# A change to a kernel

A Trainium2 kernel in raw Bass. Each change is traced through the code before it is run; then its result is given, and at the end why.

## The inputs

From the reference program:

~~~python
kernel_name = 'mk_early_fusion_d1_tok_img768_r4_377022'
~~~

The reference program's inputs, by name, type and shape:

~~~text
x: float32 [32, 3, 64, 64]
txt: float32 [32, 32, 192]
L0_tok_gamma: float32 [3840]
L0_tok_beta: float32 [3840]
L0_tok_W: float32 [3840, 192]
L0_tok_b: float32 [192]
L0_attn_w_qkv: float32 [192, 576]
L0_attn_w_proj: float32 [192, 192]
L0_attn_b_proj: float32 [192]
L0_attn_temperature: float32 [12, 1, 1]
L0_ffn_b2: float32 [192]
L0_ffn_W1: int32 [768, 192]
L0_ffn_b1: int32 [768]
L0_ffn_W2: int32 [192, 768]
L0_ffn_gelu_lut: int32 [64]
~~~

## The kernel

This version passes the check below. Parts that the changes do not touch are left out, as marked.

~~~python
import struct
from contextlib import ExitStack
import concourse.bass as bass
from concourse import mybir
ALU = mybir.AluOpType
ACT = mybir.ActivationFunctionType
AX = mybir.AxisListType
F32 = mybir.dt.float32
BF16 = mybir.dt.bfloat16
I32 = mybir.dt.int32
ds = bass.ds
P = 128
NB = 32
NTOK = 48
NPATCH = 4
E = 192
EC = 96
C2 = E // EC
T = NTOK // 4
TT = NPATCH
NROW = NB * NTOK
PIX = 16
WIN = PIX + 2
CH = 3
ROWS = CH * WIN
NXM = 6
NA = WIN // NXM
KC = WIN * NXM
NCH = NA * CH
# ... lines 30 to 33 left out
PATCH_DIM = PIX * PIX * 15
SHIFTS = ((0, 0), (0, -1), (0, 1), (-1, 0), (1, 0))
NS = len(SHIFTS)
ORDER = (0, 1, 2, 3, 4)
ALL, FIRST, REST = range(6), range(3), range(3, 6)
SP_WEIGHTS = ((0, ALL), (2, ALL), (3, REST), (4, ALL))
ACT_WEIGHTS = ((1, ALL), (3, FIRST))
HEADS = 12
D = 16
PAIRS = HEADS // 2
KPAD = 64
SCALE = D ** -0.5
NI = NB // 2
EPS = 1e-5
F = 768
FC = F // P
SIGN = (1, 3, 5)
LUT = 64
GT = 4
NG = T // GT
NORM_ACT = 3
NGT = GT * P
MAGIC = 1.5 * 2.0 ** 23
S_IN = 0.02
M1 = 0.02 * 0.01 / 0.05
# ... lines 59 to 66 stand in the diff
TEXT_AFTER = (0, 0, 0, 8)
TEXT_EARLY = 6
TOGETHER = ((0, 1), (2,), (3,))
BIAS_BETWEEN = ((4, 5, 6, 7), (8, 9), (10, 11))
Y_BANKS = (0, 1, 3, 7, 0, 1)
B_QT = 2
# ... lines 73 to 78 stand in the diff
def exists(i):
    return 0 <= i < NI
def placement(s, xm):
    oy, ox = SHIFTS[s]
    a0 = 0 if xm - 1 - ox >= 0 else 1
    x0 = NXM * a0 + xm - 1 - ox
    return x0, a0, (PIX - 1 - x0) // NXM + 1, NXM * (1 + oy) + xm
def bits(value):
    return struct.unpack("<I", struct.pack("<f", value))[0] >> 16
def two_counts(first, second):
    return struct.unpack("<f", struct.pack("<I", bits(second) << 16 | bits(first)))[0]
def build(nc, x, txt, gamma, beta, w_tok, b_tok, w_qkv, w_proj, b_proj, temp, b2, w1, b1, w2, lut, out):
    with ExitStack() as ctx:
        def sb(name, shape, dt=F32):
            return ctx.enter_context(nc.sbuf_tensor(name, shape, dt))
        def sem(name):
            return ctx.enter_context(nc.semaphore(name))
        ps = ctx.enter_context(nc.psum_tensor("ps", [P, 8, 512], F32))
        psb = ps[:, :, :].bitcast(BF16)
        ident = sb("ident", [P, P])
        identb = sb("identb", [P, P], BF16)
        ones = sb("ones", [P, P])
        onesb = sb("onesb", [P, 2, P], BF16)
        zcol = sb("zcol", [P, ROWS])
        place = sb("place", [WIN, NPL])
# ... lines 104 to 114 left out
        warm = sb("warm", [P, 1])
# ... lines 116 to 136 left out
        var1 = sb("var1", [P, T])
        less_mean = sb("less_mean", [P, T])
        text_off = sb("text_off", [P, T])
        rstd = sb("rstd", [P, T])
        hnt_mem = sb("hnt_mem", [P, C2 * NB * KPAD])
        hnt = hnt_mem[0:EC, :].rearrange("p (c n) -> p c n", c=C2)
        wqkv = sb("wqkv", [EC, C2, 3 * E])
        wp = sb("wp", [EC, C2, E])
        bp = sb("bp", [P, E])
        q_ab = sb("q_ab", [P, 2, 4 * NTOK + KPAD - NTOK])
        q_c = sb("q_c", [P, 2, 2 * NTOK + KPAD - NTOK])
        vb = sb("vb", [P, 2, 2, 2, PAIRS, 2, D])
# ... lines 149 to 151 left out
        pt = wa_mem[:, 0:at_sm].rearrange("p (b j m k) -> p b j m k", b=2, j=PAIRS, m=2)
# ... lines 153 to 156 left out
        pr = xs_mem[:, 0:4 * HEADS * KPAD].rearrange("p (b n k) -> p b n k", b=4, n=HEADS)
        rs = sb("rs", [P, 2, HEADS])
        aot = xc_mem[0:EC, 0:C2 * NROW].rearrange("p (c n) -> p c n", c=C2)
# ... lines 160 to 172 left out
        b1i = sb("b1i", [P, FC], I32)
        b1f = sb("b1f", [P, FC])
        tfast = sb("tfast", [P, FC])
        afast = sb("afast", [P, FC])
        tall = sb("tall", [P, FC, LUT])
        w1i = sb("w1i", [P, FC, E], I32)
        w1b = sb("w1b", [P, FC, E], BF16)
        w1t = sb("w1t", [EC, C2, FC, P], BF16)
        w2i = sb("w2i", [EC, C2, F], I32)
        w2b = sb("w2b", [EC, C2, F], BF16)
        w2t = sb("w2t", [P, FC, E], BF16)
# ... lines 184 to 196 left out
        qt = sb("qt", [EC, 2, C2, NGT], BF16)
        g = xs_mem[:, 0:FC * NGT].bitcast(BF16).rearrange("p (b n k) -> p b n k", b=2, n=FC)
        pool_step = sem("pool_step")
        dve_step = sem("dve_step")
# ... lines 201 to 209 left out
        dmask_ready = sem("dmask_ready")
        exp_table = sem("exp_table")
        sqrt_table = sem("sqrt_table")
# ... lines 213 to 250 left out
        q_ready = sem("q_ready")
        k_ready = sem("k_ready")
        v_ready = sem("v_ready")
        scores_ps = sem("scores_ps")
        masked = sem("masked")
# ... lines 256 to 262 left out
        pt_ready = sem("pt_ready")
        o_ps = sem("o_ps")
        aot_ready = sem("aot_ready")
# ... lines 266 to 268 left out
        wsum_bank = sem("wsum_bank")
# ... lines 270 to 275 left out
        ln2v = sem("ln2v")
# ... lines 277 to 297 left out
        def window(t):
            at = PIX * t - 1
            parts = {0: ((1, NXM - 1), (NXM, WIN - NXM)), TT - 1: ((0, WIN - NXM), (WIN - NXM, NXM - 1))}.get(t, ((0, WIN),))
            return [(d0, n, xs_rows[:, :, at + d0:at + d0 + n]) for d0, n in parts]
# ... lines 302 to 314 left out
        hnt_tok = hnt[:, :, :].rearrange("p c (b n) -> p c b n", n=KPAD)[:, :, :, 0:NTOK].rearrange(
# ... lines 316 to 328 left out
        def place_weights(eng, s, parts):
            eng.wait_ge(wa_zero[s], 1)
            for xm in parts:
                x0, a0, na, at = placement(s, xm)
                eng.dma_start(wa[at:at + NXM * (PIX - 1) + 1:NXM, s, CH * a0:CH * (a0 + na), :].rearrange("p (a c) e -> p a (c e)", c=CH),
                              w_rows[:, x0:PIX:NXM, s * CH:s * CH + CH, :].rearrange("y x c e -> y x (c e)")).then_inc(w_in[s], 16)
        def hnt_copy(act, t, n):
            act.wait_ge(hnt_ps, n + 1)
            nc.scalar.copy(hnt_tok[:, :, t], ps[0:EC, n % 3, 0:2 * P].rearrange("p (c b q) -> p c b q", c=2, q=4)).then_inc(hnt_ready, 1)
# ... lines 338 to 344 left out
        def normalize(t):
            nc.vector.tensor_scalar(hn[:, t], h[:, t], mv[:, t, 0:1], rstd[:, t:t + 1],
                                    ALU.subtract, ALU.mult).then_inc(hn_ready, 1)
        def turn(pe, t, n):
# ... lines 349 to 354 left out
            for c in range(C2):
                last = nc.tensor.transpose(ps[0:EC, n % 3, c * P:(c + 1) * P], hn[:, t, c * EC:(c + 1) * EC], ident[:, :])
            last.then_inc(hnt_ps, 1)
        block = ctx.enter_context(nc.Block())
        @block.sync
        def _(sp):
# ... lines 361 to 366 left out
            for a, b, at in ((0, E, 0), (E + P, 2 * E, E), (E, E + P, 2 * P), (2 * E, 3 * E, 2 * E)):
                sp.dma_start(wqkv[:, :, at:at + b - a],
                             w_qkv.rearrange("(c p) n -> p c n", p=EC)[:, :, a:b]).then_inc(wqkv_in, 16)
            sp.dma_start(tempb[:, :], temp.rearrange("h a b -> (a b h)").partition_broadcast(P)).then_inc(temp_in, 16)
            sp.dma_start(bp[:, :], b_proj.partition_broadcast(P)).then_inc(bp_in, 16)
            sp.dma_start(wp[:, :, :], w_proj.rearrange("(c p) n -> p c n", p=EC)).then_inc(wp_in, 16)
            sp.dma_start(lutb[:, :], lut.partition_broadcast(P)).then_inc(lut_in, 16)
            sp.dma_start(b1i[:, :], b1.rearrange("(p i) -> p i", i=FC)).then_inc(b1_in, 16)
            sp.dma_start(w1i[:, :, :], w1.rearrange("(p i) e -> p i e", i=FC)).then_inc(w1_in, 16)
            sp.dma_start(b2b[:, :], b2.partition_broadcast(P)).then_inc(b2_in, 16)
            sp.dma_start(w2i[:, :, :], w2.rearrange("(c p) n -> p c n", p=EC)).then_inc(w2_in, 16)
# ... lines 378 to 387 left out
        def _(pool):
# ... lines 389 to 408 left out
            gp.memset(onesb[:, 1], 2.0)
            gp.memset(onesb[:, 0], 1.0).then_inc(consts_ready, 1)
# ... lines 411 to 414 left out
            then(gp.affine_select(out=eye[:, :], in_=eye[:, :], compare_op=ALU.not_equal, fill=1.0,
                                  base=-KPAD, pattern=[[-1, NTOK]], channel_multiplier=1))
            gp.memset(q_ab[:, :, 4 * NTOK:], 0.0)
            gp.memset(q_c[:, :, 2 * NTOK:], 0.0).then_inc(pads_zero, 1)
            gp.iota(kidx[:, :], pattern=[[1, LUT]], base=0, channel_multiplier=0).then_inc(pads_zero, 1)
            gp.memset(vb[:, :, :, :, :, :, :], 0.0).then_inc(pads_zero, 1)
            gp.memset(hnt[:, :, :].rearrange("p c (b n) -> p c b n", n=KPAD)[:, :, :, NTOK:KPAD], 0.0).then_inc(pads_zero, 1)
            pool.wait_ge(gbp_ready, 1)
            for n, s in enumerate(ORDER):
                pool.wait_ge(w_in[s], 16 * 6)
                scale = gbp[:, 0, s, 0:CP].unsqueeze(2).broadcast_to([KC, CP, E])
                if n == 0:
                    gp.tensor_tensor(we[:, 0:CP], wa[:, s, 0:CP], scale, ALU.mult).then_inc(folded, 1)
                else:
                    if n >= 2:
                        pool.wait_ge(folded, n)
                    gp.tensor_tensor(scaled[:, :, :], wa[:, s, 0:CP], scale, ALU.mult).then_inc(scaled_ready, 1)
                    pool.wait_ge(scaled_ready, n)
                    pool.wait_ge(folded, n)
                    gp.tensor_tensor(we[:, 0:CP], we[:, 0:CP], scaled[:, :, :], ALU.add).then_inc(folded, 1)
            pool.wait_ge(temp_in, 16)
            then(gp.tensor_tensor(dheads[:, :], eye[:, :].unsqueeze(1).broadcast_to([P, HEADS, NTOK]),
                                  tempb[:, :].unsqueeze(2).broadcast_to([P, HEADS, NTOK]), ALU.mult))
            then(gp.tensor_scalar(dheads[:, :], dheads[:, :], -1.0, 1.0, ALU.mult, ALU.add))
# ... lines 439 to 447 stand in the diff
            def add_bias(t):
                if t >= TT:
                    pool.wait_ge(text_ready, t - TT + 1)
                else:
                    pool.wait_ge(hn_ready, t + 1)
                gp.tensor_tensor(h[:, t], h[:, t], bp[:, :], ALU.add).then_inc(h_bias, 1)
            pool.wait_ge(bp_in, 16)
            pool.wait_ge(var_ready, 1)
            gp.tensor_tensor(rstd_t[:, :], var_t[:, :], mhalf[:, 0:TT], ALU.pow).then_inc(rstd_ready, 1)
            pool.wait_ge(lnv_ready, 1)
            gp.tensor_tensor(rstd[:, TT:T], var1[:, TT:T], mhalf[:, 0:T - TT], ALU.pow).then_inc(text_scaled, 1)
            pool.wait_ge(text_scaled, 1)
            pool.wait_ge(text_mean, 1)
            gp.tensor_tensor(text_off[:, TT:T], less_mean[:, TT:T], rstd[:, TT:T], ALU.mult).then_inc(text_scaled, 1)
            for n, tiles in enumerate(TOGETHER):
                lo, hi = tiles[0], tiles[-1] + 1
                pool.wait_ge(lnv_ready, n + 2)
                gp.tensor_tensor(rstd[:, lo:hi], var1[:, lo:hi], mhalf[:, 0:hi - lo], ALU.pow).then_inc(lns_ready, 1)
                for t in BIAS_BETWEEN[n]:
                    add_bias(t)
            def shift(i, buf):
                pool.wait_ge(max_ready, i + 1)
                gp.tensor_tensor(sm[:, buf], sm[:, buf],
                                 mx[:, buf].unsqueeze(2).broadcast_to([P, HEADS, NTOK]),
                                 ALU.subtract).then_inc(shifted, 1)
            def divide(i, buf):
                pool.wait_ge(rs_ready, i + 1)
# ... lines 475 to 489 stand in the diff
                for t in range(GT * gi, GT * gi + GT):
                    gp.tensor_tensor(h[:, t], h[:, t], cb[:, :], ALU.add).then_inc(h2_bias, 1)
                pool.wait_ge(h2_bias, GT * (gi + 1))
            def add_residual(gi):
                for k in range(2):
                    pool.wait_ge(yo_scaled, 2 * gi + k + 1)
                    r = slice(GT * gi + 2 * k, GT * gi + 2 * k + 2)
                    gp.tensor_tensor(yo[:, r], yo[:, r], h[:, r], ALU.add).then_inc(y_ready, 1)
            add_constant(0)
            add_constant(1)
            add_constant(2)
            add_residual(0)
            add_residual(1)
            pool.wait_ge(y_last, 2)
            pool.wait_ge(y_ready, 4)
            pool.dma_start(out_txt[:, 3], yo[3:P:4, TT:T, :]).then_inc(out_pool, 16)
            pool.wait_ge(out_pool, 16)
        @block.scalar
        def _(act):
            a = nc.scalar
            act.dma_start(gb[:, 0], gamma.rearrange("(y k) -> y k", y=PIX)).then_inc(gb_in, 16)
            act.dma_start(gb[:, 1], beta.rearrange("(y k) -> y k", y=PIX)).then_inc(gb_in, 16)
            load_rows(act, 2)
            load_rows(act, 3)
# ... lines 514 to 516 left out
            a.activation(warm[:, :], zcol[:, 0:1], ACT.Exp).then_inc(exp_table, 1)
# ... lines 518 to 557 left out
            for t in range(TT, T):
                a.activation(hn[:, t], h[:, t], ACT.Identity, bias=text_off[:, t:t + 1], scale=rstd[:, t:t + 1]).then_inc(text_ready, 1)
            for n in range(T):
                hnt_copy(act, n + TT if n < T - TT else n - (T - TT), n)
            def w_copy(u):
                act.wait_ge(wt_ps, u + 1)
                bank = WT_BANKS[u % 2]
                if u < 2:
                    a.copy(w1t[:, :, 3 * u:3 * u + 3, :].rearrange("p c n k -> p n c k"),
                           psb[0:EC, bank, 0:6 * P].rearrange("p (n c k) -> p n c k", n=3, c=C2)).then_inc(wt_ready, 1)
                else:
                    a.mul(w2t[:, u % 2:FC:2, :], psb[:, bank, 0:3 * E].rearrange("p (n e) -> p n e", n=3),
                          0.5 if u % 2 in SIGN else 1.0).then_inc(wt_ready, 1)
            def q_copy(i):
                gp = i // 2 % 2
                act.wait_ge(proj_ps, i + 2)
                if later(i, 4):
                    act.wait_ge(scores_ps, i - 2)
                a.mul(q_ab[:, gp, 0:4 * NTOK], ps[:, B_QA, 0:4 * NTOK], SCALE).then_inc(q_ready, 1)
                a.mul(q_c[:, gp, 0:2 * NTOK], ps[:, B_QA, AT_C:AT_C + 2 * NTOK], SCALE).then_inc(q_ready, 1)
            def v_copy(i):
                act.wait_ge(pv_ps, i + 2)
                if later(i, 4):
                    act.wait_ge(o_ps, i - 2)
                for eo in range(2):
                    rows = slice(KPAD * eo, KPAD * eo + KPAD)
                    a.copy(vb[rows, i // 2 % 2, :, :, :, eo, 0:D].rearrange("p b m j d -> p (b m j) d"),
                           ps[rows, B_QA:B_QB + 1, AT_V:AT_V + E].rearrange("p b (n d) -> p b n d", d=D)).then_inc(v_ready, 1)
            def exp(i, buf):
                act.wait_ge(shifted, i + 1)
                if later(i, 4):
                    act.wait_ge(pt_ps, 2 * (i - 3))
                a.activation(pr[:, i % 4, :, 0:NTOK], sm[:, buf], ACT.Exp).then_inc(probs_ready, 1)
            def pt_copy(i, buf):
                if later(i, 2):
                    act.wait_ge(o_ps, i - 1)
                for n, (bank, pairs) in enumerate(((B_PT + 1, slice(4, PAIRS)), (B_PT, slice(0, 4)))):
                    act.wait_ge(pt_ps, 2 * i + n + 1)
                    count = pairs.stop - pairs.start
# ... lines 597 to 603 stand in the diff
            act.wait_ge(pads_zero, 5)
# ... lines 605 to 635 stand in the diff
                a.sqrt(rstd[:, GT * gi:GT * gi + GT], rstd[:, GT * gi:GT * gi + GT]).then_inc(ln2s, 1)
            def ln2_norm(gi):
                act.wait_ge(rq_ready, 2 * (gi + 1))
                if gi >= 2:
                    act.wait_ge(qb_ready, gi - 1)
                for k in range(NORM_ACT):
                    t = GT * gi + k
                    a.activation(qn[:, gi % 2, k], h[:, t], ACT.Identity, bias=bq[:, t:t + 1],
                                 scale=rq[:, t:t + 1]).then_inc(qn_ready, 1)
            def qt_copy(gi):
                act.wait_ge(qt_ps, gi + 1)
                if gi >= 2:
                    act.wait_ge(f1_ps, FC * (gi - 1))
                a.copy(qt[:, gi % 2], psb[0:EC, B_QT, :].rearrange("p (c k) -> p c k", c=2)).then_inc(qt_ready, 1)
            def signs(gi, chunks=SIGN):
                for n in chunks:
                    job = FC * gi + n
                    act.wait_ge(f1_ps, job + 1)
                    if gi >= 2:
                        act.wait_ge(f2_ps, 2 * (gi - 1))
                    with act.If(n_steps < 2):
                        a.activation(g[:, gi % 2, n, :], ps[:, HID_BANKS[job % len(HID_BANKS)], :], ACT.Sign,
                                     bias=afast[:, n:n + 1]).then_inc(g_act, 1)
            def scale_out(gi):
                for k in range(2):
# ... lines 661 to 670 left out
            signs(0, SIGN[:2])
            qt_copy(1)
            ln2_norm(2)
            signs(0, SIGN[2:])
# ... lines 675 to 680 left out
        def _(dve):
# ... lines 682 to 693 left out
            for rows, low, high, middle in ((slice(2, WIN - 2), 1.0, 4.0, 5.0), (slice(1, WIN - 1, PIX - 1), 1.0, 3.0, 4.0),
# ... lines 695 to 697 left out
                last = count[:, :, rows, WIN // 2 - 1:WIN // 2]
                if low:
                    v.memset(last, two_counts(high, low)).then_inc(count_ready, 1)
                else:
                    v.memset(last.bitcast(I32), bits(high)).then_inc(count_ready, 1)
            dve.wait_ge(gbw_zero, 1)
            for s, (oy, ox) in enumerate(SHIFTS):
                dve.wait_ge(gb_ps, ROW_SHIFTS.index(oy) + 1)
                v.tensor_copy(gbw[:, :, s, 1 + ox:1 + ox + PIX, :],
                              gb_bank(ROW_SHIFTS.index(oy))[:, :, :, s * CH:s * CH + CH]).then_inc(gbw_ready, 1)
# ... lines 708 to 755 left out
            v.tensor_scalar(var1[:, TT:T], mv[:, TT:T, 1], EPS, None, ALU.add).then_inc(lnv_ready, 1)
            def steps_of_table(part):
# ... lines 758 to 779 left out
                if part == 3:
                    then(v.tensor_scalar(tfast[:, :], b1f[:, :], -1.0, lcol[:, 1:2], ALU.mult, ALU.add))
                    v.tensor_scalar(afast[:, :], tfast[:, :], -1.0, 0.5, ALU.mult, ALU.add)
                    v.tensor_tensor(tall[:, :, :], thr[:, :].unsqueeze(1).broadcast_to([P, FC, LUT]),
                                    b1f[:, :].unsqueeze(2).broadcast_to([P, FC, LUT]), ALU.subtract)
# ... lines 785 to 791 left out
                    then(v.tensor_scalar(cbf[:, :], lcol[:, 7:8], lf[:, 0:1], ZP_G, ALU.add, ALU.add))
                    then(v.tensor_scalar(cbf[:, :], cbf[:, :], S_OUT, None, ALU.mult))
            dve.wait_ge(brow_ready, 1)
            dve.wait_ge(rstd_ready, 1)
            for n, tiles in enumerate(TOGETHER):
                lo, hi = tiles[0], tiles[-1] + 1
                for t in tiles:
                    dve.wait_ge(tok_ps, t + 1)
                    v.scalar_tensor_tensor(h[:, t], ps[:, 4 + t, 0:E], rstd_t[:, t:t + 1], brow[:, :],
                                           ALU.mult, ALU.add).then_inc(h_ready, 1)
                dve.wait_ge(h_ready, hi)
                layernorm_stats(tiles, then)
                v.tensor_scalar(var1[:, lo:hi], mv[:, lo:hi, 1], EPS, None, ALU.add).then_inc(lnv_ready, 1)
                steps_of_table(n)
                dve.wait_ge(lns_ready, n + 1)
                for t in tiles:
                    normalize(t)
            steps_of_table(3)
            steps_of_table(4)
            dve.wait_ge(dmask_ready, 6)
            def own_keys(i):
                dve.wait_ge(proj_ps, i + 2)
                if later(i, 4):
                    dve.wait_ge(scores_ps, i - 2)
                for keys, at, n in ((ks_ab[:, i // 2 % 2].rearrange("p b m n k -> p (b m) n k"), 0, 4), (ks_c[:, i // 2 % 2], AT_C, 2)):
# ... lines 817 to 827 stand in the diff
                dve.wait_ge(masked, i + 1)
                v.tensor_reduce(mx[:, buf], sm[:, buf], AX.X, ALU.max).then_inc(max_ready, 1)
            def row_sum(i, buf):
                dve.wait_ge(probs_ready, i + 1)
                if later(i, 2):
                    dve.wait_ge(divided, i - 1)
                v.tensor_reduce(rs[:, buf], pr[:, i % 4, :, 0:NTOK], AX.X, ALU.add).then_inc(summed, 1)
                dve.wait_ge(summed, i + 1)
# ... lines 836 to 853 stand in the diff
            n_steps = dve.value_load(steps_i[0:1, 0:1], min_val=0, max_val=LUT)
            dve.wait_ge(h_bias, T)
            def residual(u):
                r = slice(2 * u, 2 * u + 2)
                dve.wait_ge(y_ps, u + 1)
                v.tensor_tensor(h[:, r], h[:, r], ps[:, Y_BANKS[u], 0:2 * E].rearrange("p (t e) -> p t e", t=2),
                                ALU.add).then_inc(h2_ready, 1)
                dve.wait_ge(h2_ready, u + 1)
                for t in range(2 * u, 2 * u + 2):
                    v.bn_stats(stats[:, t, :], h[:, t]).then_inc(stats_ready, 1)
            def variances(gi):
                r = slice(GT * gi, GT * gi + GT)
                dve.wait_ge(stats_ready, GT * (gi + 1))
                for t in range(GT * gi, GT * gi + GT):
                    ins = v.bn_aggr(mv[:, t, :], stats[:, t, :])
                then(ins)
                v.tensor_scalar(rstd[:, r], mv[:, r, 1], EPS, None, ALU.add).then_inc(ln2v, 1)
            def factors(gi):
                r = slice(GT * gi, GT * gi + GT)
                dve.wait_ge(ln2s, gi + 1)
                then(v.reciprocal(rq[:, r], rstd[:, r]))
                then(v.tensor_scalar(rq[:, r], rq[:, r], 1.0 / S_IN, None, ALU.mult))
                v.scalar_tensor_tensor(bq[:, r], mv[:, r, 0], -1.0, rq[:, r], ALU.mult, ALU.mult).then_inc(rq_ready, 2)
                dve.wait_ge(rq_ready, 2 * (gi + 1))
            def normalize_last(gi):
# ... lines 879 to 889 left out
            def steps_of(gi, chunks=range(FC)):
                for n in chunks:
                    job = FC * gi + n
                    mine = n not in SIGN
                    done = g_dve if mine else g_act
                    same = [k for k in range(FC) if (k in SIGN) == (n in SIGN)]
                    count_of = len(same) * gi + same.index(n)
# ... lines 897 to 949 left out
        def _(pe):
            mm = nc.tensor.matmul
            tr = nc.tensor.transpose
            def keep_clock(n, bank):
                for _ in range(n):
                    mm(ps[:, bank, 0:P], ones[:, :], ones[:, :], start=True, stop=True)
            pe.wait_ge(ones_ready, 1)
            keep_clock(4, 0)
            pe.wait_ge(ident_ready, 1)
            pe.wait_ge(gb_in, 32)
            for n, oy in enumerate(ROW_SHIFTS):
                mm(ps[0:WIN, 4 + n, 0:2 * PIX * 15], row_shift[:, 1 - oy:1 - oy + WIN], gb[:, :, :].rearrange("p k j -> p (k j)"),
# ... lines 962 to 964 left out
            for xm in range(NXM):
                last = mm(ps[0:KC, 3, 0:2 * NS * NCH].rearrange("p (k a c) -> p k a c", a=NA, c=CH),
# ... lines 967 to 969 left out
            last.then_inc(gbp_ps, 1)
            keep_clock(16, 0)
            def turn_windows(t):
                pe.wait_ge(centred[t], 3)
                for c0 in range(0, NCH, 3):
# ... lines 975 to 977 left out
                    for k in range(3):
                        last = tr(ps[0:KC, j % 2, k * P:(k + 1) * P], xc[:, t, (c0 + k) * KC:(c0 + k + 1) * KC], ident[:, :])
                    last.then_inc(xt_ps, 1)
            def bias_row(n, s):
                pe.wait_ge(w_in[s], 16 * 6)
                for ch in range(NCH):
                    j = (n * NCH + ch) % 4
                    last = mm(ps[32 * j:32 * j + 32, 3, 0:E], gbp[:, 1, s, ch:ch + 1].broadcast_to([KC, 32]), wa[:, s, ch],
                              start=(n == 0 and ch < 4), stop=(n == NS - 1 and ch >= NCH - 4),
                              tile_position=(0, 32 * j), skip_group_check=True)
                if n == NS - 1:
                    last.then_inc(bpart_ps, 1)
# ... lines 990 to 995 left out
            def turn_weights(u):
                if u >= 2:
                    pe.wait_ge(wt_ready, u - 1)
                bank = WT_BANKS[u % 2]
                for k in range(3):
                    for c in range(C2):
                        if u < 2:
                            last = tr(psb[0:EC, bank, (2 * k + c) * P:(2 * k + c + 1) * P], w1b[:, 3 * u + k, c * EC:(c + 1) * EC], identb[:, :])
                        else:
                            last = tr(psb[:, bank, k * E + c * EC:k * E + (c + 1) * EC], w2b[:, c, 2 * k + u % 2:F:FC], identb[0:EC, 0:EC])
                last.then_inc(wt_ps, 1)
            def tokens(t):
                for ch in range(NCH):
                    last = mm(ps[:, 4 + t, 0:E], xt[:, t, ch], we[:, ch], start=(ch == 0), stop=(ch == NCH - 1))
                last.then_inc(tok_ps, 1)
            pe.wait_ge(xt_act, TT * 3)
            pe.wait_ge(folded, NS)
            pe.wait_ge(we_ready, NCH - CP)
            turned = 0
            for t in range(TT):
                tokens(t)
                for n in range(turned, turned + TEXT_AFTER[t]):
                    turn(pe, n + TT, n)
                turned += TEXT_AFTER[t]
                if t == 0:
                    pe.wait_ge(bpart_ready, 1)
                    pe.wait_ge(btok_in, 16)
                    mm(ps[:, 3, 0:E], ones[:, :], bpart[:, :], start=True, stop=False)
                    mm(ps[:, 3, 0:E], ones[0:1, :], btok[:, :], start=False, stop=True).then_inc(brow_ps, 1)
            pe.wait_ge(brow_ready, 1)
            for t in range(TT):
                turn(pe, t, T - TT + t)
                keep_clock((0, 0, 2, 4)[t], 3)
            pe.wait_ge(wqkv_in, 16 * 4)
            pe.wait_ge(hnt_ready, T)
            pe.wait_ge(pads_zero, 5)
            def images(c, i, n):
                return hnt[:, c, i * 2 * KPAD:i * 2 * KPAD + n * KPAD].rearrange("p (m k) -> p m k", m=n)[:, :, 0:NTOK]
            def project(i):
# ... lines 1035 to 1054 stand in the diff
                    for m in range(2):
                        for c in range(C2):
                            for eo in range(2):
                                image = 2 * (i + b) + m
                                last = mm(ps[KPAD * eo:KPAD * eo + KPAD, B_QA + b, AT_V + m * EC:AT_V + (m + 1) * EC],
                                          hnt[:, c, image * KPAD:(image + 1) * KPAD],
# ... lines 1061 to 1076 stand in the diff
                                q, k = q_ab[rows, gp, (2 * buf + m) * NTOK:(2 * buf + m) * NTOK + KPAD], ks_ab[rows, gp, buf, m]
                            else:
# ... lines 1079 to 1091 stand in the diff
                    if j == 5:
# ... lines 1093 to 1108 stand in the diff
            project(0)
            pe.wait_ge(w_cast, 2)
            pe.wait_ge(dve_consts, 2)
            pe.wait_ge(h_ready, TT)
# ... lines 1113 to 1149 stand in the diff
            pe.wait_ge(wp_in, 16)
            def out_proj(u):
                if Y_BANKS[u] in Y_BANKS[:u]:
                    pe.wait_ge(h2_ready, Y_BANKS.index(Y_BANKS[u]) + 1)
                for t in range(2):
                    tile = 2 * u + t
                    for c in range(C2):
                        last = mm(ps[:, Y_BANKS[u], t * E:(t + 1) * E], aot[:, c, tile * P:(tile + 1) * P], wp[:, c],
                                  start=(c == 0), stop=(c == 1))
                last.then_inc(y_ps, 1)
            def turn_q(gi):
                pe.wait_ge(qb_ready, gi + 1)
                if gi >= 1:
                    pe.wait_ge(qt_ready, gi)
                for c in range(C2):
                    for k in range(GT):
                        last = tr(psb[0:EC, B_QT, (GT * c + k) * P:(GT * c + k + 1) * P],
                                  qb[:, gi % 2, k, c * EC:(c + 1) * EC], identb[:, :])
                last.then_inc(qt_ps, 1)
            def wait_steps(gi, n):
                mine = [k for k in range(FC) if (k in SIGN) == (n in SIGN)]
                pe.wait_ge(g_act if n in SIGN else g_dve, len(mine) * gi + mine.index(n) + 1)
            def ffn_in(gi, chunks=range(FC)):
                pe.wait_ge(qt_ready, gi + 1)
                for n in chunks:
                    job = FC * gi + n
                    if job >= len(HID_BANKS):
                        wait_steps(*divmod(job - len(HID_BANKS), FC))
                    elif HID_BANKS[job] in Y_BANKS:
                        pe.wait_ge(h2_ready, T // 2 - Y_BANKS[::-1].index(HID_BANKS[job]))
                    for c in range(C2):
                        last = mm(ps[:, HID_BANKS[job % len(HID_BANKS)], :], w1t[:, c, n], qt[:, gi % 2, c, :],
                                  start=(c == 0), stop=(c == 1))
                    last.then_inc(f1_ps, 1)
            def ffn_out(gi, halves=(0, 1)):
                pe.wait_ge(h2_ready, 4)
                pe.wait_ge(g_dve, (FC - len(SIGN)) * (gi + 1))
                pe.wait_ge(g_act, len(SIGN) * (gi + 1))
                for k in halves:
                    if gi >= 1:
                        pe.wait_ge(yo_scaled, 2 * (gi - 1) + k + 1)
                    for t in range(2):
                        for n in range(FC):
                            last = mm(ps[:, OUT_BANKS[k], t * E:(t + 1) * E], g[:, gi % 2, n, (2 * k + t) * P:(2 * k + t + 1) * P],
                                      w2t[:, n], start=(n == 0), stop=(n == FC - 1))
                    last.then_inc(f2_ps, 1)
            for u in range(T // 2 - 1):
                out_proj(u)
            keep_clock(8, HID_BANKS[0])
            turn_q(0)
            out_proj(T // 2 - 1)
            ffn_in(0, range(FC - 1))
            keep_clock(5, 3)
            turn_q(1)
            keep_clock(4, 3)
            ffn_in(0, (FC - 1,))
            ffn_in(1, range(FC - 1))
            keep_clock(6, 3)
            ffn_in(1, (FC - 1,))
# ... lines 1209 to 1232 left out
~~~

## The check

Each version is built for the chip and then run in the instruction-level simulator with its race detector on. The run must end, and the outputs must be finite and agree with the reference within bounds. A version can fail by a data race, a semaphore race, a deadlock, NaN or inf, wrong values, a read of memory that it has not written, or a refusal by the build. The simulator fills memory that was never written with NaN and refuses most reads of bytes that still belong to an earlier tile.

## Change 1, to the kernel above

~~~diff
--- before.py
+++ after.py
@@ -59,8 +59,9 @@
 S_OUT = 0.01 * 0.01
 LUT_SHIFT = 118
 ZP_G = 120.0
-PIECE_AT = ((4, 0, 2, 3, 5, 1), (2, 3, 0, 4, 1, 5))
-PIECE = 384
+PIECE_AT = ((0, 4, 2, 5, 1, 3), (0, 3, 1, 4, 2, 5))
+PIECE, FIRST_PIECE = 352, (0, 160)
+MASK_COPIES = (((0, 4), (2, 5), (1, 3)), ((0, 1), (2, 4), (3, 5)))
 def slot_of(head, buf):
     return PIECE_AT[buf][head // 2] * 2 + head % 2
 WT_BANKS = (6, 7)
@@ -73,6 +74,7 @@
 HID_BANKS = (4, 5, 6, 0, 1)
 OUT_BANKS = (3, 7)
 B_QA, B_QB, B_S, B_PT, B_O, B_SUM = 0, 1, 2, 6, 7, 2
+B_LAST = {NI - 3: 3, NI - 2: 4, NI - 1: 5}
 AT_C, AT_V, AT_O = 4 * NTOK, 6 * NTOK, 2 * P
 def later(i, n):
     return i >= n
@@ -439,9 +441,9 @@
             by_pair = dheads[:, :, :].rearrange("p (j e) k -> p j (e k)", e=2)
             for buf in range(2):
                 pieces = dmask[:, buf].rearrange("p (j e) k -> p j (e k)", e=2)
-                for at in range(0, PAIRS, 2):
-                    first, second = PIECE_AT[buf].index(at), PIECE_AT[buf].index(at + 1)
-                    gp.tensor_copy(pieces[:, at:at + 2], by_pair[:, first:second + 1:second - first]).then_inc(dmask_ready, 1)
+                for first, second in MASK_COPIES[buf]:
+                    to, then_to = PIECE_AT[buf][first], PIECE_AT[buf][second]
+                    gp.tensor_copy(pieces[:, to:then_to + 1:then_to - to], by_pair[:, first:second + 1:second - first]).then_inc(dmask_ready, 1)
             for t in range(TT):
                 pool.wait_ge(centred[t], 3)
             gp.memset(pr[:, :, :, NTOK:KPAD], 0.0).then_inc(pads_zero, 1)
@@ -475,15 +477,13 @@
                 gp.tensor_tensor(pr[:, i % 4, :, 0:NTOK], pr[:, i % 4, :, 0:NTOK],
                                  rs[:, buf].unsqueeze(2).broadcast_to([P, HEADS, NTOK]),
                                  ALU.mult).then_inc(divided, 1)
-            def step(i, buf):
-                if exists(i):
-                    shift(i, buf)
-                if exists(i - 1):
-                    divide(i - 1, 1 - buf)
             for t in range(TT):
                 add_bias(t)
-            for i in range(NI + 1):
-                step(i, i % 2)
+            for i in range(0, NI, 2):
+                shift(i, 0)
+                shift(i + 1, 1)
+                divide(i, 0)
+                divide(i + 1, 1)
             pool.wait_ge(cb_ready, 1)
             def add_constant(gi):
                 pool.wait_ge(qb_ready, min(gi + 2, NG))
@@ -597,7 +597,8 @@
                     a.copy(pt[:, buf, pairs], ps[:, bank, 0:count * P].rearrange("p (j m k) -> p j m k", j=count, m=2)[:, :, :, 0:NTOK]).then_inc(pt_ready, 1)
             def aot_copy(i):
                 act.wait_ge(o_ps, i + 1)
-                o = ps[0:EC, B_O, AT_O:AT_O + C2 * 2 * NTOK].rearrange("p (c m k) -> p c m k", c=2, m=2)
+                bank, at = (B_LAST[i], 0) if i in B_LAST else (B_O, AT_O)
+                o = ps[0:EC, bank, at:at + C2 * 2 * NTOK].rearrange("p (c m k) -> p c m k", c=2, m=2)
                 for c in range(C2):
                     a.copy(aot_img[:, c, :, 2 * i:2 * i + 2, :].rearrange("p t m q -> p m t q"),
                            o[:, c].rearrange("p m (t q) -> p m t q", q=4)).then_inc(aot_ready, 1)
@@ -605,31 +606,37 @@
             q_copy(0)
             w_copy(0)
             w_copy(1)
-            q_copy(2)
-            def step(i, buf):
-                if exists(i - 2):
-                    pt_copy(i - 2, buf)
-                if exists(i):
-                    exp(i, buf)
+            def steps(i):
                 if exists(i - 3):
-                    aot_copy(i - 3)
-                if buf == 0 and exists(i):
-                    v_copy(i)
-                if buf == 1 and exists(i + 3):
-                    q_copy(i + 3)
+                    pt_copy(i - 3, 1)
+                if exists(i - 4):
+                    aot_copy(i - 4)
+                if exists(i + 2):
+                    q_copy(i + 2)
                 if i == 0:
                     w_copy(2)
                     w_copy(3)
-            for i in range(NI):
-                step(i, i % 2)
+                if exists(i - 2):
+                    pt_copy(i - 2, 0)
+                exp(i, 0)
+                if exists(i - 3):
+                    aot_copy(i - 3)
+                exp(i + 1, 1)
+                if exists(i - 2):
+                    v_copy(i - 2)
+            for i in range(0, NI, 2):
+                steps(i)
+            pt_copy(NI - 3, 1)
+            v_copy(NI - 2)
+            aot_copy(NI - 4)
+            pt_copy(NI - 2, 0)
+            aot_copy(NI - 3)
+            pt_copy(NI - 1, 1)
+            aot_copy(NI - 2)
+            aot_copy(NI - 1)
             act.wait_ge(wsum_bank, 1)
             a.copy(wsum[:, :], ps[:, B_SUM, 0:E]).then_inc(wsum_ps, 1)
             a.sqrt(warm[:, :], rstd[:, 0:1]).then_inc(sqrt_table, 1)
-            pt_copy(NI - 2, 0)
-            aot_copy(NI - 3)
-            aot_copy(NI - 2)
-            pt_copy(NI - 1, 1)
-            aot_copy(NI - 1)
             n_steps = act.value_load(steps_i[0:1, 0:1], min_val=0, max_val=LUT)
             def ln2_std(gi):
                 act.wait_ge(ln2v, gi + 1)
@@ -817,11 +824,11 @@
                     v.tensor_tensor(keys, ps[:, B_QB, at:at + n * NTOK].rearrange("p (m k) -> p m k", m=n).unsqueeze(2).broadcast_to([P, n, 2, NTOK]),
                                     own_head[:, :].unsqueeze(1).unsqueeze(3).broadcast_to([P, n, 2, NTOK]), ALU.mult).then_inc(k_ready, 1)
             def mask(i, buf):
-                dve.wait_ge(scores_ps, i + 1)
+                dve.wait_ge(scores_ps, i + 2 - buf)
                 if later(i, 2):
                     dve.wait_ge(probs_ready, i - 1)
                 v.tensor_tensor(sm[:, buf].rearrange("p (j e) k -> p j (e k)", e=2),
-                                ps[:, B_S:B_S + 5, :].rearrange("p b k -> p (b k)")[:, 0:PAIRS * PIECE].rearrange(
+                                ps[:, B_S:B_S + 5, :].rearrange("p b k -> p (b k)")[:, FIRST_PIECE[buf]:FIRST_PIECE[buf] + PAIRS * PIECE].rearrange(
                                     "p (j k) -> p j k", j=PAIRS)[:, :, 0:2 * NTOK],
                                 dmask[:, buf].rearrange("p (j e) k -> p j (e k)", e=2), ALU.mult).then_inc(masked, 1)
             def row_max(i, buf):
@@ -836,18 +843,14 @@
                 v.reciprocal(rs[:, buf], rs[:, buf]).then_inc(rs_ready, 1)
             dve.wait_ge(dve_consts, 2)
             own_keys(0)
-            mask(0, 0)
-            row_max(0, 0)
-            own_keys(2)
-            def step(i, buf):
-                if exists(i + 1):
-                    mask(i + 1, 1 - buf)
-                    row_max(i + 1, 1 - buf)
-                row_sum(i, buf)
-                if buf == 1 and exists(i + 3):
-                    own_keys(i + 3)
-            for i in range(NI):
-                step(i, i % 2)
+            for i in range(0, NI, 2):
+                for buf in range(2):
+                    mask(i + buf, buf)
+                    row_max(i + buf, buf)
+                if exists(i + 2):
+                    own_keys(i + 2)
+                row_sum(i, 0)
+                row_sum(i + 1, 1)
             dve.wait_ge(wsum_ps, 1)
             dve.wait_ge(b2_in, 16)
             v.scalar_tensor_tensor(cb[:, :], wsum[:, :], cbf[:, 0:1], b2b[:, :], ALU.mult, ALU.add).then_inc(cb_ready, 1)
@@ -1035,20 +1038,20 @@
                 if later(i, 2):
                     pe.wait_ge(q_ready, i)
                     pe.wait_ge(k_ready, i)
-                if later(i, 4):
-                    pe.wait_ge(v_ready, i - 2)
-                for bank, at in ((B_QA, 0), (B_QB, 2 * P)):
-                    for c in range(C2):
-                        mm(ps[:, bank, 0:4 * NTOK], wqkv[:, c, at:at + P], images(c, i, 4), start=(c == 0), stop=(c == 1))
+                if later(i, 6):
+                    pe.wait_ge(v_ready, i - 4)
                 for bank, at in ((B_QA, P), (B_QB, P + KPAD)):
                     for c in range(C2):
                         for b in range(2):
-                            last = mm(ps[KPAD * b:KPAD * b + KPAD, bank, AT_C:AT_C + 2 * NTOK], wqkv[:, c, at:at + KPAD], images(c, i + b, 2),
-                                      start=(c == 0), stop=(c == 1), tile_position=(0, KPAD * b))
+                            mm(ps[KPAD * b:KPAD * b + KPAD, bank, AT_C:AT_C + 2 * NTOK], wqkv[:, c, at:at + KPAD], images(c, i + b, 2),
+                               start=(c == 0), stop=(c == 1), tile_position=(0, KPAD * b))
+                for bank, at in ((B_QA, 0), (B_QB, 2 * P)):
+                    for c in range(C2):
+                        last = mm(ps[:, bank, 0:4 * NTOK], wqkv[:, c, at:at + P], images(c, i, 4), start=(c == 0), stop=(c == 1))
                 last.then_inc(proj_ps, 2)
             def project_values(i):
-                pe.wait_ge(q_ready, min(i + 4, NI))
-                pe.wait_ge(k_ready, min(i + 4, NI))
+                pe.wait_ge(q_ready, min(i + 6, NI))
+                pe.wait_ge(k_ready, min(i + 6, NI))
                 if later(i, 2):
                     pe.wait_ge(v_ready, i)
                 for b in range(2):
@@ -1061,16 +1064,16 @@
                                           wqkv[:, c, 2 * E:3 * E].rearrange("p (j e d) -> p e j d", e=2, d=D)[:, eo],
                                           start=(c == 0), stop=(c == 1), tile_position=(0, KPAD * eo))
                 last.then_inc(pv_ps, 2)
-            def scores(i, buf):
+            def scores(i):
                 gp = i // 2 % 2
-                pe.wait_ge(q_ready, i + 2 - buf)
-                pe.wait_ge(k_ready, i + 2 - buf)
-                if later(i, 1):
+                pe.wait_ge(q_ready, i + 2)
+                pe.wait_ge(k_ready, i + 2)
+                if later(i, 2):
                     pe.wait_ge(masked, i)
-                for pairs in (range(4), range(4, PAIRS)):
+                for lot in (((0, 0), (0, 1), (0, 2), (0, 3)), ((1, 0), (1, 1), (1, 2), (1, 3)), ((0, 4), (0, 5), (1, 4), (1, 5))):
                     for m in range(2):
-                        for j in pairs:
-                            at = PIECE * PIECE_AT[buf][j]
+                        for buf, j in lot:
+                            at = FIRST_PIECE[buf] + PIECE * PIECE_AT[buf][j]
                             row = 32 * (j if j < 4 else 2 * buf + j - 4)
                             rows = slice(row, row + 32)
                             if j < 4:
@@ -1079,13 +1082,13 @@
                                 q, k = q_c[rows, gp, m * NTOK:m * NTOK + KPAD], ks_c[rows, gp, m]
                             last = mm(ps[KPAD * m:KPAD * m + KPAD, B_S + at // 512, at % 512:at % 512 + 2 * NTOK], q,
                                       k.rearrange("p n k -> p (n k)"), start=True, stop=True, tile_position=(row, KPAD * m))
-                last.then_inc(scores_ps, 1)
+                last.then_inc(scores_ps, 2)
             def turn_probs(i, buf):
                 pe.wait_ge(divided, i + 1)
                 if later(i, 1):
                     pe.wait_ge(pt_ready, 2 * i)
                 if later(i, 2):
-                    pe.wait_ge(aot_ready, 2 * (min(i + 1, NI) - 2) if i < NI - 1 else 2 * (NI - 1))
+                    pe.wait_ge(aot_ready, 2 * (min(i, NI - 2) - 1))
                 for j in (4, 5, 0, 1, 2, 3):
                     last = tr(ps[:, B_PT + j // 4, (j % 4) * P:(j % 4) * P + P],
                               pr[:, i % 4, slot_of(2 * j, buf):slot_of(2 * j, buf) + 2, :].rearrange("p e k -> p (e k)"), ident[:, :])
@@ -1093,16 +1096,17 @@
                         last.then_inc(pt_ps, 1)
                 last.then_inc(pt_ps, 1)
             def values(i, buf):
-                pe.wait_ge(pt_ready, 2 * (i + 1) + (1 if exists(i + 2) else 0))
+                pe.wait_ge(pt_ready, 2 * (i + 1) + (1 if i not in B_LAST else 0))
                 pe.wait_ge(v_ready, i + 2 - buf)
-                if later(i, 1):
+                if later(i, 1) and i not in B_LAST:
                     pe.wait_ge(aot_ready, 2 * i)
+                bank, at_o = (B_LAST[i], 0) if i in B_LAST else (B_O, AT_O)
                 for c in range(C2):
                     for m in range(2):
                         for k in range(3):
                             j = 3 * c + k
-                            at = AT_O + (2 * c + m) * NTOK
-                            last = mm(ps[32 * k:32 * k + 32, B_O, at:at + NTOK],
+                            at = at_o + (2 * c + m) * NTOK
+                            last = mm(ps[32 * k:32 * k + 32, bank, at:at + NTOK],
                                       vb[:, i // 2 % 2, buf, m, j].rearrange("p e d -> p (e d)"), pt[:, buf, j, m],
                                       start=True, stop=True, tile_position=(0, 32 * k))
                 last.then_inc(o_ps, 1)
@@ -1113,37 +1117,39 @@
             turn_weights(0)
             turn_weights(1)
             keep_clock(2, 4)
-            scores(0, 0)
-            project(2)
-            def step(i, buf):
-                if exists(i + 1):
-                    scores(i + 1, 1 - buf)
-                if exists(i - 3):
-                    values(i - 3, 1 - buf)
-                if buf == 0:
-                    project_values(i)
+            def steps(i):
+                scores(i)
+                if exists(i - 4):
+                    values(i - 4, 0)
+                if exists(i + 2):
+                    project(i + 2)
                 if i == 0:
                     turn_weights(2)
                     turn_weights(3)
-                if i == 1:
+                if i == 2:
                     pe.wait_ge(wt_ready, 4)
-                if buf == 1 and exists(i + 3):
-                    project(i + 3)
-                if i == NI - 1:
-                    pe.wait_ge(masked, NI)
-                    for n in range(FC):
-                        last = mm(ps[:, B_SUM, 0:E], onesb[:, 1 if n in SIGN else 0], w2t[:, n], start=(n == 0), stop=(n == FC - 1))
-                    last.then_inc(wsum_bank, 1)
-                if exists(i - 1):
-                    turn_probs(i - 1, 1 - buf)
-            for i in range(NI):
-                step(i, i % 2)
+                if exists(i - 2):
+                    turn_probs(i - 2, 0)
+                if exists(i - 3):
+                    values(i - 3, 1)
+                if exists(i - 2):
+                    project_values(i - 2)
+                    turn_probs(i - 1, 1)
+            for i in range(0, NI, 2):
+                steps(i)
+            project_values(NI - 2)
+            values(NI - 4, 0)
+            pe.wait_ge(masked, NI)
+            for n in range(FC):
+                last = mm(ps[:, B_SUM, 0:E], onesb[:, 1 if n in SIGN else 0], w2t[:, n], start=(n == 0), stop=(n == FC - 1))
+            last.then_inc(wsum_bank, 1)
+            keep_clock(2, B_LAST[NI - 1])
+            turn_probs(NI - 2, 0)
             values(NI - 3, 1)
-            keep_clock(2, B_QA)
+            keep_clock(2, B_LAST[NI - 1])
+            turn_probs(NI - 1, 1)
             values(NI - 2, 0)
-            keep_clock(2, B_QA)
-            turn_probs(NI - 1, 1)
-            keep_clock(2, B_QA)
+            keep_clock(4, B_LAST[NI - 1])
             values(NI - 1, 1)
             keep_clock(4, B_QA)
             pe.wait_ge(aot_ready, 2 * NI)
~~~

### Trace

1. Hunks in the diff's order.
 - Constants: new `PIECE_AT`, `PIECE` 352, `FIRST_PIECE`, `MASK_COPIES`, `B_LAST` {13:3, 14:4, 15:5}.
 - Pool: `dmask` copies follow `MASK_COPIES`; two shifts, then two divides, per pair.
 - ACT: `aot_copy` bank choice; new step order; the `wsum` copy and the `warm` sqrt now follow every `aot_copy`.
 - DVE: `mask` wait and window, loop by pairs.
 - PE: `project` reordered with new `v_ready` wait; `project_values` wait; `scores` does both buffers; `turn_probs` and `values` waits and banks; new loop and tail.

2. Score addresses. Buffer 0, pairs 0..5: 0, 1408, 704, 1760, 352, 1056. Buffer 1: 160, 1216, 512, 1568, 864, 1920. With 96 columns each:
 - Bank 2 holds 0-96, 160-256, 352-448.
 - Bank 3 holds 192-288, 0-96, 352-448.
 - Bank 4 holds 384-480, 32-128, 192-288.
 - Bank 5 holds 224-320, 32-128, 384-480.
 Nothing overlaps or crosses a bank. The `mask` window for buffer 1 ends at 160+2112=2272, below 2560, and its last element is 2015.

3. Do two row tiles meet in one bank? The Trainium skill's PSUM page says writes from different row tiles of one tiling mode into one bank and quadrant collide when nothing orders them. Lot 0 sends rows 0, 32, 64, 96 to banks 2, 4, 3, 5. Lot 1 (1216 is bank 4, 512 bank 3) gives the same map. Lot 2: (0,4) row 0 bank 2; (0,5) row 32 bank 4; (1,4) row 64 bank 3; (1,5) row 96 bank 5. Each row tile keeps its own bank throughout.

4. Mask order. Buffer 0: (0,4) goes to slots 0,1; (2,5) to 2,3; (1,3) to 4,5. Buffer 1: (0,1) to 0,3; (2,4) to 1,2; (3,5) to 4,5. The source slices, such as `by_pair[2:6:3]`, name the same pairs. Six increments remain for `dve.wait_ge(dmask_ready, 6)`. `slot_of` uses the same table in `turn_probs`.

5. Score semaphores. `last.then_inc(scores_ps, 2)` gives i+2; `mask(0,0)` and `mask(1,1)` both wait for 2. `scores(i)` waits `masked` at i, meaning both masks of the previous pair are done. `q_copy(i+2)` waits `scores_ps` at i, which is `scores(i-2)`, the last reader of that `gp`. `mask(i)` waits `probs_ready` i-1, which frees `sm` and, behind `shift`, `mx`.

6. Banks 0 and 1. `project_values(i-2)` waits `q_ready` and `k_ready` at i+4, hence after both reads of `project(i+2)`. Its `v_copy` on ACT and `own_keys` on DVE both read bank 1: can they meet? `own_keys(i+4)` needs `project(i+4)`, which waits `v_ready` at i, exactly `v_copy(i-2)`. For i=2, `project(4)` precedes `project_values(0)`, and `project(6)` waits `v_ready` 2. Accumulation groups in these banks run one after another or in different quadrants, so a `start` clears nothing still open.

7. Bank 7 holds probability transposes at 0-256 and values at 256-448.
 - `turn_probs(t)` waits `aot_ready` 2(t-1). Before `turn_probs(2)` PE has issued `values(0)`, needing 2; before `turn_probs(3)`, `values(1)`, needing 4. At t=14 and 15 it waits 26, `aot_copy(12)`, and 12 is the last value block in bank 7.
 - `values(t)` waits `pt_ready` 2(t+1)+1. The last transposes before it are t+1, and `pt_copy` takes bank 7 first, so that read is over. `values(12)` waits 27.
 - `values(13..15)` write banks 3, 4, 5 after `pe.wait_ge(masked, NI)`. `keep_clock` into bank 5 comes before `values(15)`, with no reader.

8. Buffers. `pt_copy(i)` waits `o_ps` i-1, meaning `values(i-2)`. `exp(i)` waits `pt_ps` 2(i-3), meaning `turn_probs(i-4)`, so a `pr` slot is free. `v_copy(t)` waits `o_ps` t-2, freeing that `vb` half. `row_sum` waits `divided` i-1 for `rs`.

9. Can queues block in a ring? First trip: PE does `scores(0)`, `project(2)`, `turn_weights(2)`, `turn_weights(3)`. ACT does `q_copy(2)` (`proj_ps` 4), `w_copy`, `exp(0)`, `exp(1)`; DVE needs `proj_ps` 4 before `row_sum(0)`. All are supplied.
 Middle, i=6: `values(2)` needs `pt_ready` 7 (`pt_copy(3)`, first on ACT, on the transposes of PE's step 4), `v_ready` 4, `aot_ready` 4. `turn_probs(4)` needs `pt_ready` 8 and `aot_ready` 6 (`aot_copy(2)` after `values(2)`). `values(3)` needs `pt_ready` 9, so ACT passes `q_copy(8)`, which `project(8)` has fed. `turn_probs(5)` needs `aot_ready` 8, so ACT passes `exp(6)`, whose shift depends on `scores(6)`. `v_copy(4)` follows `exp(7)`. No back edge.
 Tail: `project_values(14)` needs `v_ready` 14; `values(12)` `pt_ready` 27; `turn_probs(14)` 28 and `aot_ready` 26, behind `v_copy(14)` on `pv_ps` 16; `turn_probs(15)` 30; `values(15)` 32. ACT's last trip (`v_copy(12)`, for `v_ready` 14) and its tail supply these in order.

10. Moved `wsum` copy. It reads bank 2; `turn_q(0)` later writes `B_QT` = 2. DVE waits `wsum_ps` before the LN2 work feeding `qb_ready`, which also takes ACT's `ln2_norm`, queued after the copy. Bank 2 is not in `Y_BANKS`. DVE's wait does not block `row_sum(15)`, queued earlier.

11. Moved sqrt. `a.sqrt(warm[:, :], rstd[:, 0:1])` reads `rstd`; `variances(0)` writes `rstd[:, 0:4]` on DVE. Before, the later `aot_copy` and PE's `aot_ready` wait ordered them. Now the sqrt follows `aot_copy(15)` and `wsum_ps`, so neither signal covers it. `variances` itself waits only for `stats_ready` and, through `then`, for `dve_step`. The instruction increments `sqrt_table`, and no waiter is printed: the DVE call site of `variances` and lines 897 to 949 are left out. A dedicated semaphore on this one instruction would serve such a wait, but no printed line closes it.

12. Closing. `keep_clock(4, B_QA)` follows `values(15)`, which waited `v_ready` 16, so the read of bank 0 is over. `out_proj` waits `aot_ready` 32, covering banks 3 and 7 and, for the later hidden banks, 4 and 5.

13. Weighing. Banks, counts and queue orders agree on every trip traced. The riskiest new accesses are the packed scores, closed by the row-to-bank map of `PIECE_AT`, and the shared bank 7, closed by the `aot_ready` and `pt_ready` waits. The one open doubt is the WAR on `rstd` with the moved sqrt, which would be a data race if nothing waits for `sqrt_table`. The forecast is a pass, with that doubt kept.

Verdict before the run: it passes the check (chance of passing: 71 in 100).

### Result

The version failed with a data race.

~~~text
RaceCondition: Single-core race (core 0)
WRITE(rstd) without proper synchronization with prior op READ(rstd) which is Activation instruction #180, but this WRITE is only synchronized with Activation instructions through #179.
Prior Instruction I-672 : ACT Activation out=[dt.float32@warm_set:[[1, 128], [1, 1]]] in=[dt.float32@rstd_set:[[12, 128], [1, 1]], 0, 1, 0] func=ActivationFunctionType.Sqrt  update:S[sqrt_table]++1
Current Instruction I-1186 : DVE TensorScalarPtr wait:S[dve_step]>=30 out=[dt.float32@rstd_set:[[12, 128], [1, 4]]] in=[dt.float32@mv_set+1:[[24, 128], [2, 4]], 0.00001] op0=AluOpType.add reverse0=False op1=AluOpType.bypass reverse1=False apply_transpose=False is_tensor_scalar_addr=False is_scalar_tensor_tensor=False is_tensor_tensor_scan=False negate_second_output=False  update:S[ln2v]++1
~~~

## Trying a fix

Step 11 found this. ACT instruction #180 is `a.sqrt(warm[:, :], rstd[:, 0:1])`; DVE's `ln2v` write is covered only through #179, the `wsum` copy. The moved sqrt lost its ordering. DVE needs a wait on `sqrt_table`, placed before `residual` and `variances`.

~~~diff
--- before.py
+++ after.py
@@ -857,4 +857,5 @@
             n_steps = dve.value_load(steps_i[0:1, 0:1], min_val=0, max_val=LUT)
             dve.wait_ge(h_bias, T)
+            dve.wait_ge(sqrt_table, 1)
             def residual(u):
                 r = slice(2 * u, 2 * u + 2)
~~~

The wait counts the one increment that the sqrt itself carries, so every later DVE write of `rstd` comes after the read. No ring can form: the sqrt directly follows the `wsum` copy, for which DVE has already waited, and itself waits for nothing from DVE beyond that. What remains is a left-out use of `sqrt_table` or a later race that this one hid; both look unlikely. Chance of passing: 88 in 100.

The patched version passed the check.

The run confirms that waiting on `sqrt_table` removes the reported race and shows no second fault; the patched version was not run on a chip. The patch cures the fault and keeps the moved sqrt. `residual(0)` and its statistics now also wait, though only the `rstd` write in `variances` needs the order. The wait could stand just before that write.

## Why change 1 failed

The deciding rule is that engines run unsynchronised, which the Trainium skill's overview page states: a write on one engine needs a wait that covers an earlier read on another.

Before the change, `pt_copy(NI - 2, 0)` to `aot_copy(NI - 1)` followed the sqrt. PE's `pe.wait_ge(aot_ready, 2 * NI)`, then `y_ps`, which `residual` awaits, carried that order to DVE.

The order is truly missing on a chip. Yet the sqrt result goes to `warm`, apparently a table warm-up, and DVE must first pass a matmul, a residual add and statistics. Visible harm is doubtful (not run).

The trace in hindsight. Step 11 found the exact pair and the lost `aot_ready` order, then left it open: "A dedicated semaphore on this one instruction would serve such a wait, but no printed line closes it." Step 13 forecast a pass all the same, resting on a possible unseen `sqrt_table` wait.

The printed lines pointed to a failure. The passing code had needed no `sqrt_table` wait for this pair, because the trailing copies covered it, and the change added none. The patched version adds that wait and passes.

Step 11's "neither signal covers it" is right. Step 7's order holds too: `steps(4)` issues `values(0, 0)` before `turn_probs(2, 0)`, whose `aot_ready` wait is 2.

To carry over. When a change moves an instruction behind signalling instructions of its engine, check whether its accesses were ordered only by an increment that now comes before it on that queue. Then find the wait that covers them before the next conflicting access of those bytes on another engine.
